# A change to a kernel

A Trainium2 kernel in raw Bass. Each change is traced through the code before it is run; then its result is given, and at the end why.

## The inputs

From the reference program:

~~~python
kernel_name = 'mk_flamingo_gated_d4_seqx_r8_8a6472'
~~~

The reference program's inputs, by name, type and shape:

~~~text
x: float32 [4, 512, 128]
ctx_1024: float32 [4, 77, 128]
mask_BxSxS2_bk0: bool [4, 512, 77]
mask_Bx1x1xS2_bf1: bool [4, 1, 1, 77]
g_xattn: float32 [4]
g_ffn: float32 [4]
L0_xattn_Wq: float32 [128, 128]
L0_xattn_bq: float32 [128]
L0_xattn_Wk: float32 [128, 128]
L0_xattn_bk: float32 [128]
L0_xattn_Wv: float32 [128, 128]
L0_xattn_bv: float32 [128]
L0_xattn_Wo: float32 [128, 128]
L0_xattn_bo: float32 [128]
L0_ffn_router_w: float32 [128, 8]
L0_ffn_router_b: float32 [8]
L0_ffn_expert_w: float32 [8, 128, 128]
L0_ffn_expert_b: float32 [8, 128]
L1_xattn_Wq: float32 [128, 128]
L1_xattn_Wk: float32 [128, 128]
L1_xattn_Wv: float32 [128, 128]
L1_xattn_gq: float32 [128]
L1_xattn_bq: float32 [128]
L1_xattn_gk: float32 [128]
L1_xattn_bk: float32 [128]
L1_xattn_gv: float32 [128]
L1_xattn_bv: float32 [128]
L1_ffn_gate_w: float32 [8, 128]
L1_ffn_wg: float32 [8, 512, 128]
L1_ffn_bg: float32 [8, 512]
L1_ffn_wi: float32 [8, 512, 128]
L1_ffn_bi: float32 [8, 512]
L1_ffn_wo: float32 [8, 128, 512]
L1_ffn_bo: float32 [8, 128]
L2_xattn_Wq: float32 [128, 1024]
L2_xattn_bq: float32 [1024]
L2_xattn_Wk: float32 [128, 1024]
L2_xattn_bk: float32 [1024]
L2_xattn_Wv: float32 [128, 1024]
L2_xattn_bv: float32 [1024]
L2_xattn_Wo: float32 [1024, 128]
L2_xattn_bo: float32 [128]
L2_ffn_g1: float32 [128]
L2_ffn_Wq: float32 [128, 128]
L2_ffn_Wdkv: float32 [128, 64]
L2_ffn_Wuk: float32 [64, 128]
L2_ffn_Wuv: float32 [64, 128]
L2_ffn_Wo: float32 [128, 128]
L2_ffn_g2: float32 [128]
L2_ffn_gate_w: float32 [128, 8]
L2_ffn_w1: float32 [8, 128, 256]
L2_ffn_w2: float32 [8, 256, 128]
L3_xattn_w_q: float32 [128, 128]
L3_xattn_b_q: float32 [128]
L3_xattn_w_k: float32 [128, 128]
L3_xattn_b_k: float32 [128]
L3_xattn_w_v: float32 [128, 128]
L3_xattn_b_v: float32 [128]
L3_xattn_w_o: float32 [128, 128]
L3_xattn_b_o: float32 [128]
L3_ffn_Wp1: float32 [128, 128]
L3_ffn_bp1: float32 [128]
L3_ffn_Wp2: float32 [128, 8]
L3_ffn_bp2: float32 [8]
L3_ffn_W1: float32 [8, 128, 256]
L3_ffn_b1: float32 [8, 256]
L3_ffn_W2: float32 [8, 256, 128]
L3_ffn_b2: float32 [8, 128]
L3_ffn_Wo: float32 [128, 128]
L3_ffn_bo: float32 [128]
~~~

## The kernel

This version passes the check below. Parts that the changes do not touch are left out, as marked.

~~~python
import numpy as np
import concourse.bass as bass
from concourse import mybir
from contextlib import ExitStack
F32 = mybir.dt.float32
BF16 = mybir.dt.bfloat16
F16 = mybir.dt.float16
I32 = mybir.dt.int32
U8 = mybir.dt.uint8
ALU = mybir.AluOpType
ACT = mybir.ActivationFunctionType
AX = mybir.AxisListType
B, S, D = 4, 512, 128
KEYS = 77
H, HD = 16, 8
HD2 = 64
P = 128
TB = S // P
NT = B * TB
HK = H * KEYS
RG = 4
GK = H // RG * KEYS
CK = B * KEYS
NC = -(-HK // P)
LAST = HK - (NC - 1) * P
# ... lines 26 to 32 left out
PIECES = 3
BANK = 512
NEG = -3.0e38
SEL = HID2 + J2 + J2 * D + 1
# ... lines 37 to 41 left out
SLOTS = NT * P * K2 // P + E - 1
EXPERT = 2 * HID1 + 2 * J1 + HID1
# ... lines 44 to 49 left out
X0, F0, X1, F1, X2, MLA, MOE, X3, F3 = range(9)
KV1 = 2
ROUNDS = {X0: 1, F0: 1, X1: 2, F1: 1, X2: 1, MLA: 2, MOE: 1, X3: 1, F3: 1}
TURNED = {X0: 1, F0: 1, X1: 2, F1: 1, X2: 1, MLA: 1, MOE: 1, X3: 1, F3: 1}
# ... lines 54 to 60 stand in the diff
KV_PS0 = {X0: 0, X1: 2, X2: 3, X3: 3 + H}
KV_SB0 = {X0: 0, X3: 2}
FOLD = {X0: 0, X1: 1, X3: 2}
WARM = {F1: 10, MLA: 18, MOE: 10, F3: 10}
# ... lines 65 to 70 stand in the diff
LAG = 5
RINGS = 3
HOLD = 4
SIGNS = 96
# ... lines 75 to 78 left out
def extra(k):
    for name, every, offset, first, count in (("keys", 16, -20, 1, B), ("queries", 16, -18, 1, B), ("values", 16, -6, 0, B),
                                              ("turn", 4, -3, 0, QUADS), ("out", 8, 15, 0, UNITS),
                                              ("mix", 16, 24, 0, B), ("write", 16, 27, 0, B)):
        n, rest = divmod(k - offset, every)
# ... lines 84 to 89 stand in the diff
READS = {e: sum(a != "write" for a, _ in EXTRAS[:n + 1]) for n, e in enumerate(EXTRAS)}
class Tile:
    def __init__(self, g, u, k):
        self.k = k
        self.n = k if g is None else g * u + k
        self.group = k // TB if g is None else (g + k // TB if u == TB else None)
    def slot(self, m):
        return self.k % m
# ... lines 98 to 114 left out
    def __init__(self, eng, sem, base=0):
        self.eng, self.sem, self.base, self.k = eng, sem, base, 0
# ... lines 117 to 120 left out
GROUPS = {
# ... lines 122 to 141 left out
def build(nc, x_in, packed, w_ffn1, w_moe, w_mla, split2, w_ffn3, rope, mask1, mask3, normed1, sums1, out):
    ctx = ExitStack()
    with ctx:
        def sb(name, shape, dt=F32):
            return ctx.enter_context(nc.sbuf_tensor(name, shape, dt))
        def sem(name):
            return ctx.enter_context(nc.semaphore(name))
        W = sb("W", [P, PACKED])
        def w(name, rows=P):
            a, n = PLACE[name]
            return W[0:rows, a:a + n]
        x = sb("x", [P, NT, D])
        FT = sb("FT", [P, B * S])
        xn_s = sb("xn_s", [P, TB, D])
        xnT_s = sb("xnT_s", [P, S])
# ... lines 157 to 160 left out
        VW = sb("VW", [P, B, NC, D])
        VBD = sb("VBD", [P, HK])
        att = sb("att", [P, 4, HK])
        PT = sb("PT", [P, 2, NC, P])
        C = sb("C", [P, B * HK])
        U = sb("U", [P, E * EXPERT])
        mask_u8 = sb("mask_u8", [P, NT * KEYS], U8)
        mask3_u8 = sb("mask3_u8", [P, CK], U8)
# ... lines 169 to 171 left out
        stats = sb("stats", [P, NT, 6])
        mv = sb("mv", [P, NT, 2])
        ve = sb("ve", [P, NT])
        msq = sb("msq", [P, NT])
# ... lines 176 to 181 stand in the diff
        rec = sb("rec", [P, TB, RG, 2])
        w_all = sb("w_all", [P, NT, E])
        w_c = sb("w_c", [P, TB, E])
# ... lines 185 to 188 left out
        wT_s = att_flat[0:E, 2 * HK:2 * HK + B * S].rearrange("e (i p) -> e i p", p=P)
        wT_c = PT[0:E, 0, 0:TB, :]
# ... lines 191 to 196 stand in the diff
        vT_s = PT[:, 0, 0:4, :].rearrange("p c n -> p (c n)")[:, 0:CK]
        kA_s = att[:, 0, 2 * CK:3 * CK]
# ... lines 199 to 264 left out
        bo3 = att_flat[:, 2 * HK + 2 * J2 * S + 6 * B * E:2 * HK + 2 * J2 * S + 6 * B * E + D]
        G3 = att_flat[:, 2 * HK + 2 * J2 * S:2 * HK + 2 * J2 * S + 6 * B * E].rearrange("p (k b e) -> p k b e", k=6, e=E)
        wide = PT[:, :, 0:E, :]
# ... lines 268 to 274 stand in the diff
        s_stats, s_aggr, s_ve, s_rstd, s_xn = map(sem, ("stats_done", "aggregated", "var_eps", "rstd_done", "normed"))
        turned, turned_sb = sem("turned"), sem("turned_copied")
        x_new = sem("x_new")
        gate_chain, exp_gate = sem("gate_chain"), sem("exp_gate")
# ... lines 279 to 284 stand in the diff
        kbd, vbd, vw_ps, vw_sb, vw_bo = map(sem, ("kbd_done", "vbd_done", "vw_ps", "vw_sb", "vw_bo"))
        fold_ps, fold_act, fold_dve = sem("fold_ps"), sem("fold_act"), sem("fold_dve")
# ... lines 287 to 301 left out
        up_ps, silu, gated, down_ps = map(sem, ("up_ps", "silu", "gated", "down_ps"))
# ... lines 303 to 310 left out
        gi_set, wo_set = sem("gi_set"), sem("wo_set")
# ... lines 312 to 319 stand in the diff
            return LAYER[s] * NT
        def wait(eng, sm, value):
            if isinstance(value, int) and value <= 0:
# ... lines 323 to 329 stand in the diff
            return bass.ds(b * TB + i, n)
        def cols(b, n=S):
            return bass.ds(b * n, n)
# ... lines 333 to 335 left out
        def heads(a):
            return a.rearrange("p (h k) -> p h k", k=KEYS)
# ... lines 338 to 345 left out
        def over_keys(a):
            return a.unsqueeze(2).to_broadcast([P, H, KEYS])
# ... lines 348 to 365 left out
        def starts(eng, s):
            if s > X0:
                eng.wait_ge(x_new, XNEW0[s])
        block = ctx.enter_context(nc.Block())
        @block.sync
        def _(sp):
            for sm, n in CREDITS:
                sp.sem_inc(sm, n)
            def load(dst, src, g):
# ... lines 375 to 389 stand in the diff
                sp.wait_ge(sent[r], 16 * len(range(r, SLOTS, SENT)))
            for b in range(B):
# ... lines 392 to 401 stand in the diff
                sp.dma_start(split2[side, b].rearrange("i p n -> p i n"), pieces).then_inc(out_done, 16)
            def stack(side, n):
                b, c = divmod(n, 4)
                sp.wait_ge((k_spilled, q_spilled)[side], 16 * (b + 1))
# ... lines 406 to 413 left out
            for n in range(QUADS):
                if n < HOLD:
                    sp.wait_ge(rows_zero, 2 * (n + 1))
                else:
                    sp.wait_ge(kq_ps, WAYS * TB * (n - HOLD + 1))
# ... lines 419 to 432 left out
        def _(pe):
            mm = pe.matmul
            ident = w("ident")
# ... lines 436 to 440 left out
            def turn(nth, rounds, rows=P, s=None, b=0):
                pe.wait_ge(s_xn, TB * rounds)
                two = s is not None and turn_bank(s, 1) != 7
                pe.wait_ge(turned_sb, nth if two else nth + 1)
                bank = 7 if s is None else turn_bank(s, b)
                for i in range(TB):
                    src = xn1[:, b * TB + i, 0:D] if s == F1 else xn_at[nth % 2][0:rows, i, :]
                    t = pe.transpose(ps[:, bank, i * rows:(i + 1) * rows], src, ident[0:rows, 0:rows])
                t.then_inc(turned, 1)
            def prepare(s, after):
                starts(pe, s)
                first = B if s == MLA else 0
                ahead = 1 if turn_bank(s, 1) != 7 else 0
                if s in WARM:
                    pe.wait_ge(turned_sb, TURN0[s] + 1)
                    keep_warm(WARM[s])
                for b in range(B + ahead):
                    if b < B:
                        if b == 0 and ahead:
                            pe.wait_ge(turned_sb, TURN0[s] + 1)
                        turn(TURN0[s] + b, ROUND0[s] + first + b + 1, s=s, b=b)
                    if after is not None and b >= ahead:
                        after(b - ahead)
            def turned_copied(s, b):
                pe.wait_ge(turned_sb, TURN0[s] + b + 2)
# ... lines 466 to 471 left out
            def weighted_bias(n, rows):
# ... lines 473 to 477 left out
                for b in range(B):
                    pe.wait_ge(wT_sb, n * B + b + 1)
                    for i in range(TB):
                        t = mm(ps[:, 2 + b, i * D:(i + 1) * D], wT_s[:, b * TB + i, :], rows, start=True, stop=True)
                    t.then_inc(wb_ps, 1)
# ... lines 483 to 507 stand in the diff
                               w("ctxT")[:, b * KEYS:(b + 1) * KEYS], w("1wkv"), start=True, stop=True)
                    t.then_inc(kv_ps, 1)
                    for r in range(KV1):
                        turn(TURN0[X1] - KV1 + r, ROUND0[X1] - KV1 + r + 1, rows=KEYS)
                    fold_values(s, ident, 0)
                else:
                    pe.wait_ge(out_sb, SLOTS)
                    pe.wait_ge(wo_set, SLOTS)
                    for u in range(FOLDS):
# ... lines 517 to 520 left out
                        rows = slice(r, r + HD2)
# ... lines 522 to 524 left out
                        mm(ps[:, u % 6, 0:CK], lhs, (kT2, kT2, vT2)[k][c][rows, :], start=True, stop=True).then_inc(fold_ps, 1)
# ... lines 526 to 536 left out
            def cross(s):
                n0 = tiles_before(s)
                def score(t):
# ... lines 540 to 552 left out
                    else:
                        for g in range(RG):
                            rows = slice(32 * g, 32 * g + 32)
# ... lines 556 to 562 left out
                def turn_probs(t):
                    pe.wait_ge(probs, t.n + n0 + 3)
                    if isinstance(t.n, int) and t.n == 0 and s != X2:
# ... lines 566 to 582 stand in the diff
                        for c in range(4 * k, min(4 * k + 4, NC)):
                            m = P if c < NC - 1 else LAST
                            q = mm(attended(s, t), PT[0:m, t.slot(2), c, :],
                                   batch(VW, t.group)[0:m, c * D:(c + 1) * D], start=(c == 0), stop=(c == NC - 1))
                    q.then_inc(attn_out, 1)
# ... lines 588 to 600 stand in the diff
                per = E * TB
                x0 = XNEW0[MOE]
                pe.wait_ge(x_new, x0)
                def chunk(c):
                    def up(u):
                        e, j = divmod(u, J2)
                        pe.wait_ge(silu, c * units + UNIT0 + u - 1)
                        mm(ps[:, u % 2, :], W1M[:, e, j * P:(j + 1) * P], FT[:, cols(c)], start=True, stop=True)\
                            .then_inc(up_ps, 1)
                    def down(u):
                        e, j = divmod(u, J2)
                        pe.wait_ge(silu, c * units + UNIT0 + u + 1)
# ... lines 613 to 617 left out
                        t.then_inc(down_ps, 1)
# ... lines 619 to 651 left out
            def routed():
# ... lines 653 to 682 left out
                for t in range(SLOTS + 2):
                    if t < SLOTS:
                        turn_rows(t)
                    if 0 <= t - 1 < SLOTS:
                        up(t - 1)
# ... lines 688 to 700 stand in the diff
                wait(pe, e0_scaled, t - 1)
# ... lines 702 to 706 left out
            pe.wait_ge(turned_sb, TURN0[F0] + B + 1)
# ... lines 708 to 710 left out
            def q1(b):
# ... lines 712 to 714 left out
                t.then_inc(q_ps, 1)
# ... lines 716 to 726 left out
            pe.wait_ge(ld["d"], 16)
            def latents(b):
                turned_copied(MLA, b)
# ... lines 730 to 736 stand in the diff
            prepare(MLA, latents)
            pe.wait_ge(mla_sb, B)
# ... lines 739 to 771 left out
            def score(step, way):
                n, g = divmod(step, WAYS)
                t, i = WAYS * step + way, TB - 1 - way
                if g == 0 and way == 0:
                    pe.wait_ge(stacked[n % HOLD], 16 * 2 * PIECES * PIECES * (n // HOLD + 1))
                wait(pe, qk_max, t - RINGS + 1)
                mm(ps[:, 2 * (t % RINGS), 0:(i + 1) * P], queries[0:STACK, n % HOLD, g, i * P:(i + 1) * P],
                   keys[0:STACK, n % HOLD, g, 0:(i + 1) * P], start=True, stop=True).then_inc(qk_ps, 1)
            def score_by_key(step, j):
# ... lines 781 to 785 left out
                rows = SIGNS + PIECES * WAYS
# ... lines 787 to 804 left out
            for k in STEPS:
# ... lines 806 to 820 left out
                if ahead:
                    score(k + LEAD, 3)
# ... lines 823 to 829 stand in the diff
                pe.wait_ge(q_sb, b + B + 1)
                if b >= 3:
                    pe.wait_ge(roped, b - 2)
                mm(ps[:, 3 + b % 3, :], w("rot"), FT[:, b * S:(b + 1) * S], start=True, stop=True).then_inc(rot_ps, 1)
            def q3(b):
                turned_copied(X3, b)
                pe.wait_ge(q_sb, b + B)
                mm(ps[:, 6, :], w("3wq"), xnT_s[:, :], start=True, stop=True).then_inc(q_ps, 1)
# ... lines 838 to 844 left out
            pe.wait_ge(turned_sb, TURN0[F3] + B + 1)
            mm(ps[:, 6, 0:B], w("wp1"), FT[:, S - 1:B * S:S], start=True, stop=True).then_inc(pol, 1)
# ... lines 847 to 871 left out
        def _(act):
            go = act.activation
            act.wait_ge(ld["a"], 16)
            go(tg[:, :], w("gates"), ACT.Tanh).then_inc(tanh_done, 1)
            def turned_copy(s, b, k, copies):
                act.wait_ge(turned, TURN0[s] + k * B + b + 2)
                for dst, scale, bias in copies:
                    if bias is not None:
                        t = go(dst, ps[:, turn_bank(s, b), :], ACT.Identity, scale=scale, bias=bias)
                    elif scale is not None:
                        t = go(dst, ps[:, turn_bank(s, b), :], ACT.Copy, scale=scale)
                    else:
                        t = go(dst, ps[:, turn_bank(s, b), :], ACT.Copy)
                t.then_inc(turned_sb, 1)
            def copy_vw(b, k0):
                vw = VW[:, b, :, :].rearrange("p c n -> p (c n)")
                go(vw[:, 0:4 * D], ps[:, k0, :], ACT.Copy)
                go(vw[:, 4 * D:8 * D], ps[:, k0 + 1, :], ACT.Copy)
                go(vw[:, 8 * D:9 * D], ps[:, k0 + 2, 0:D], ACT.Copy)
# ... lines 891 to 911 stand in the diff
                        go(dst, ps[:, 7, 0:CK], ACT.Identity, scale=gb[:, 2 + 2 * r:3 + 2 * r],
                           bias=gb[:, 3 + 2 * r:4 + 2 * r]).then_inc(turned_sb, 1)
                    fold_values(s, 0)
# ... lines 915 to 923 left out
            def cross(s, scale):
                n0 = tiles_before(s)
                k0 = 3 if s == X2 else 4
                def stage(t):
                    act.wait_ge(scores, t.n + n0 + 1)
                    q = FT[:, bass.ds(t.n * P, P)]
                    if s == X1:
                        go(qs[:, t.slot(2), :], q, ACT.Copy, scale=HD ** -0.5).then_inc(staged, 1)
                    else:
                        go(qs[:, t.slot(2), :], q, ACT.Copy).then_inc(staged, 1)
                def exponent(t):
                    act.wait_ge(shifted, t.n + n0 + 2)
                    act.wait_ge(probsT_ps, t.n * 3 + 3 * n0 + 3)
                    go(att[:, 2 + t.slot(2), :], att[:, t.slot(2), :], ACT.Exp, scale=scale).then_inc(expd, 1)
                def evacuate(t):
                    act.wait_ge(attn_out, t.n + n0 + 1)
                    for k in range(3):
                        act.wait_ge(probsT_ps, t.n * 3 + 3 * n0 + k + 7)
                        if k < 2:
                            go(PT[:, t.slot(2), 4 * k:4 * k + 4, :].rearrange("p c n -> p (c n)"), ps[:, k0 + k, :],
                               ACT.Copy).then_inc(probsT, 1)
                        else:
                            go(PT[:, t.slot(2), 8, :], ps[:, k0 + 2, 0:P], ACT.Copy)
                            go(PT[0:LAST, t.slot(2), 9, :], ps[0:LAST, k0 + 2, P:2 * P], ACT.Copy).then_inc(probsT, 1)
# ... lines 948 to 953 stand in the diff
                go(dst, src, ACT.Exp).then_inc(exp_gate, 1)
# ... lines 955 to 959 left out
            def hidden():
                units = E * J2
                with act.Fori(0, B) as c:
                    for u in range(units):
                        act.wait_ge(up_ps, c * units + UNIT0 + u + 1)
                        act.wait_ge(down_ps, c * units + UNIT0 + u + 1)
                        go(hh[:, u % 2, :], ps[:, u % 2, :], ACT.Silu).then_inc(silu, 1)
            def routed():
                def rows(j):
# ... lines 969 to 971 left out
                    go(pickedT[:, j % 2, :], ps[:, j % 2, 0:P], ACT.Copy).then_inc(got_sb, 1)
                def swish(j):
# ... lines 974 to 976 left out
                    for c in range(J1):
# ... lines 978 to 980 left out
                        go(sg1[:, k, c * P:(c + 1) * P], ps[:, 2 + 2 * k, c * P:(c + 1) * P], ACT.Silu,
                           bias=chosen1[:, k, at:at + 1]).then_inc(silu1, 1)
# ... lines 983 to 989 left out
                for t in range(SLOTS + 2):
                    if t < SLOTS:
                        rows(t)
                    if 0 <= t - 1 < SLOTS:
                        swish(t - 1)
# ... lines 995 to 1007 stand in the diff
            gate_exp(0, 3, G[:, 1, :, :], G[:, 2, :, :])
            copy_wT(0)
            def scale0(t):
# ... lines 1011 to 1013 left out
                for e in range(HALF):
                    m = go(wide[:, t % 2, e, :], ps[:, 6 * (t % 2) + e // 4, e % 4 * D:(e % 4 + 1) * D], ACT.Copy,
                           scale=w_all[:, t, e:e + 1])
# ... lines 1017 to 1026 left out
            act.wait_ge(turned_sb, TURN0[X1] + 2 * B + 1)
# ... lines 1028 to 1031 left out
            def take_projected(us):
                for u in us:
                    c = u // 2
                    act.wait_ge(kv_ps, KV_PS0[X2] + u + 1)
                    go((kT2, vT2)[u % 2][c], ps[:, u % 6, 0:CK], ACT.Identity,
                       bias=w("2b")[:, 8 + 8 * (u % 2) + c:9 + 8 * (u % 2) + c]).then_inc(ctx_sb, 1)
# ... lines 1038 to 1092 left out
            def exponent(step, j):
                n, g = divmod(step, WAYS)
                t = WAYS * step + j
                if g == 0 and j == 0:
                    wait(act, pv_ps, n - 1)
                act.wait_ge(kq_ps, t + 1)
                go(probabilities(n, g)[:, j * S:j * S + S - j * P], ps[:, 2 * (t % RINGS) + 1, 0:S - j * P], ACT.Exp)\
                    .then_inc(kq_exp, 1)
# ... lines 1101 to 1141 left out
            def result3(t):
                act.wait_ge(r3_ps, t.n + 1)
                wait(act, o3_ps, t.n)
                go(r_s[:, :, :].rearrange("p i d -> p (i d)"), ps[:, 2, :], ACT.Identity,
                   bias=sel[:, t.slot(2), SEL - 1:SEL]).then_inc(r3_sb, 1)
            skewed_loop(act, [(gelu3, 0), (result3, 1)], B, 2)
        @block.gpsimd
        def _(pool):
# ... lines 1150 to 1152 left out
            def root(n, b, var=ve, out=rstd):
                pool.wait_ge(s_ve, n + 1)
                at = slice(b * TB, (b + 1) * TB)
                tt(out[:, at], var[:, at], minus_half[:, :], ALU.pow).then_inc(s_rstd, 1)
# ... lines 1157 to 1159 left out
            def block_values(s, b):
                pool.wait_ge(vw_ps, b + FOLD[s] * B + 1)
                tt(heads(VBD_at[b % 2]), vT_s[:, b * KEYS:(b + 1) * KEYS].unsqueeze(1).to_broadcast([P, H, KEYS]),
                   over_keys(w("hm")), ALU.mult).then_inc(vbd, 1)
            def values_and_roots(s):
                starts(pool, s)
                if s == X1:
                    for r in range(KV1):
                        root(ROUND0[X1] - KV1 + r, r)
                    pool.wait_ge(turned_sb, TURN0[X1] + 1)
                else:
                    pool.wait_ge(kv_sb, KV_SB0[s] + 2)
                block_values(s, 0)
                roots(s)
                for b in range(1, B):
                    block_values(s, b)
            def cross(s):
                n0 = tiles_before(s)
                def normalize(t):
                    pool.wait_ge(recip, t.n + n0 + 1)
                    p = heads(att[:, 2 + t.slot(2), :])
# ... lines 1181 to 1189 stand in the diff
                pool.wait_ge(e0_scaled, t + 1)
                a = wide[:, t % 2, 0:HALF // 2, :]
# ... lines 1192 to 1216 left out
            for j in range(SLOTS):
                send(j)
                if j + RING < SLOTS:
# ... lines 1220 to 1226 stand in the diff
            for b in range(B):
                add_routed(b)
            roots(X2)
            cross(X2)
            starts(pool, MLA)
# ... lines 1232 to 1238 stand in the diff
                    .then_inc(rows_zero, 1)
            fill(0)
            def split(side, b, ops):
# ... lines 1242 to 1286 left out
            def spread(n):
                wait(pool, diag_set, WAYS * n - 2)
                pool.wait_ge(extra_read, read("turn", n))
                rows = slice(SIGNS, SIGNS + PIECES * WAYS)
                pool.tensor_copy(queries[rows, n % HOLD, :, :],
                                 negT[rows, :].unsqueeze(1).to_broadcast([PIECES * WAYS, WAYS, S])).then_inc(neg_set, 1)
                pool.wait_ge(neg_set, n + 1)
            def hide_later_keys(n, g):
                pool.wait_ge(kq_exp, WAYS * (WAYS * n + g + 1))
# ... lines 1296 to 1298 left out
            for k in STEPS:
# ... lines 1300 to 1305 left out
                if 0 <= k - 1 < TB * QUADS:
                    hide_later_keys(*divmod(k - 1, WAYS))
                n, rest = divmod(k + 2, 4)
                if rest == 0 and 0 <= n < QUADS:
# ... lines 1310 to 1316 stand in the diff
                                       -NEG, NEG, ALU.mult, ALU.add)
            t.then_inc(nb_set, 1)
            values_and_roots(X3)
# ... lines 1320 to 1322 left out
        def _(dve):
            v = nc.vector
            tt, ts, stt = v.tensor_tensor, v.tensor_scalar, v.scalar_tensor_tensor
            def moments(n, src, b, rms=None, rows=P):
                counted = n - (B if n >= ROUND0[MLA] + B else 0)
                for i in range(TB):
                    v.bn_stats(stats[0:rows, b * TB + i, :], src(i)).then_inc(s_stats, 1)
                dve.wait_ge(s_stats, TB * (counted + 1))
                for i in range(TB):
                    v.bn_aggr(mv[0:rows, b * TB + i, :], stats[0:rows, b * TB + i, :]).then_inc(s_aggr, 1)
# ... lines 1333 to 1335 left out
                if rms is not None:
                    tt(msq[0:rows, at], mean, mean, ALU.mult).then_inc(scratch, 1)
# ... lines 1338 to 1341 left out
            def normed(n, n_turn, src, dst, b, rms=None, rows=P):
                dve.wait_ge(s_rstd, n + 1)
                if n_turn is not None:
                    wait(dve, turned, n_turn)
                for i in range(TB):
                    k = b * TB + i
                    if rms is not None:
                        ts(dst(i), src(i), rms[0:rows, k:k + 1], None, ALU.mult).then_inc(s_xn, 1)
                    else:
                        ts(dst(i), src(i), mv[0:rows, k, 0:1], rstd[0:rows, k:k + 1], ALU.subtract, ALU.mult)\
                            .then_inc(s_xn, 1)
            def xn_of(nth, rows=P):
                return lambda i: xn_at[nth % 2][0:rows, i, :]
            def rows_of(t, b):
                return lambda i: t[:, b * TB + i, :]
# ... lines 1357 to 1359 left out
            def norm_x(s, first=0):
                moments_of_x(s, first)
                for b in range(B):
                    if s == F1:
                        normed(ROUND0[s] + b, None, rows_of(x, b), lambda i: xn1[:, b * TB + i, 0:D], b)
                    else:
                        normed(ROUND0[s] + b, TURN0[s] + b, rows_of(x, b), xn_of(TURN0[s] + b), b)
# ... lines 1367 to 1389 left out
            def cross(s):
# ... lines 1391 to 1413 left out
                def shift(t):
                    a = heads(att[:, t.slot(2), :])
                    dve.wait_ge(rowmax, t.n + n0 + 1)
                    if s in (X1, X2):
                        tt(a, a, over_keys(mx[:, t.slot(2), :]), ALU.subtract).then_inc(shifted, 1)
# ... lines 1419 to 1429 left out
                def early_moments(t):
                    if isinstance(t.n, int) and 0 <= t.n - (NT - TB) < EARLY:
                        b = t.n - (NT - TB)
                        dve.wait_ge(x_new, XNEW0[s] + (B if s == X3 else 0) + (b + 1) * TB)
                        moments(ROUND0[s + 1] + b, rows_of(x, b), b)
                def update(t):
                    dve.wait_ge(attn_out, t.n + n0 + 3)
                    xt = x[:, bass.ds(t.n, 1), :].rearrange("p t d -> p (t d)")
# ... lines 1438 to 1444 stand in the diff
                else:
# ... lines 1446 to 1580 left out
            def routed():
# ... lines 1582 to 1618 left out
                dve.wait_ge(ld["f1"], 16)
# ... lines 1620 to 1622 left out
                for j in range(SLOTS):
# ... lines 1624 to 1626 left out
                    gate_rows(j)
                    if j + 2 < SLOTS:
# ... lines 1629 to 1641 stand in the diff
            def add_experts(t):
                dve.wait_ge(e0_ps, t + 1)
# ... lines 1644 to 1725 left out
            def beside(name, n):
                if name == "out":
# ... lines 1728 to 1731 left out
                    v.reciprocal(rec[:, :, :, :].unsqueeze(4), o[:, :, :, :, HD:VE]).then_inc(m_rec, 1)
                    dve.wait_ge(m_rec, n + 1)
                    half = o_s[:, b * TB:(b + 1) * TB, c * (D // 2):(c + 1) * (D // 2)]
                    tt(half.rearrange("p i (g m d) -> p i g m d", g=WAYS, m=2), o[:, :, :, :, 0:HD],
                       rec[:, :, :, :].unsqueeze(4).to_broadcast([P, TB, WAYS, 2, HD]), ALU.mult).then_inc(extra_read, 1)
# ... lines 1737 to 1751 left out
            moments(ROUND0[MOE] + B - 1, rows_of(y, B - 1), B - 1, rms=B + 2)
            norm_y(MOE, ROUND0[MOE], rstd)
# ... lines 1754 to 1761 stand in the diff
            perb = lambda a: a.rearrange("p (b k) -> p b k", k=KEYS)
            table = lambda a: a[:, 0:KEYS].unsqueeze(1).to_broadcast([P, B, KEYS])
            c.link(v.tensor_copy(mask3_f[:, :], mask3_u8[:, :]))
# ... lines 1765 to 1768 left out
            for b in range(B):
                xb, yb = x[:, tok(b, 0, TB), :], y[:, tok(b, 0, TB), :]
                stt(xb, yb, tg[:, 6:7], xb, ALU.mult, ALU.add).then_inc(x_new, 1)
            dve.wait_ge(x_new, XNEW0[X3] + B)
# ... lines 1773 to 1775 left out
            for b in range(B):
# ... lines 1777 to 1779 left out
                tt(FT[:, cols(b)], rope_a, rope_b, ALU.add).then_inc(roped, 1)
# ... lines 1781 to 1831 left out
def _pack(i):
    f = np.float32
    ident = np.eye(P, dtype=f)
# ... lines 1835 to 1897 left out
def kernel(**inputs):
# ... lines 1899 to 1930 left out
    sums1 = nc.dram_tensor("sums1", ((K2 * NT + SLOTS) * P, D), F32, kind="Internal").ap()
# ... lines 1932 to 1936 left out
~~~

## The check

Each version is built for the chip and then run in the instruction-level simulator with its race detector on. The run must end, and the outputs must be finite and agree with the reference within bounds. A version can fail by a data race, a semaphore race, a deadlock, NaN or inf, wrong values, a read of memory that it has not written, or a refusal by the build. The simulator fills memory that was never written with NaN and refuses most reads of bytes that still belong to an earlier tile. The race detector takes semaphore waits and drains, with what follows from them, as order. Queue order serves between TensorE's matmuls and transposes, except in the row-tile case below; on another engine it does not order a compute instruction's write after an earlier compute instruction's read, whatever the distance. It also counts as data races, when nothing orders them, two engines on one PSUM bank and 32-partition quadrant, reads included; two matmuls from different row tiles of one tiling mode into one bank and quadrant; and two Pool instructions in which different Q7 cores both read or both write the same 16 partitions, the cores being counted from each operand's start partition. A wait on an engine's compute instruction covers its earlier compute instructions. Most reads of SBUF or PSUM bytes last written under another tensor's name are refused, padding included.

## Change 1, to the kernel above

~~~diff
--- before.py
+++ after.py
@@ -54,7 +54,7 @@
 def before(table, s, kv):
     return sum(B * table[i] for i in range(s)) + (kv if s > X1 else 0)
 ROUND0 = {s: before(ROUNDS, s, KV1) + (KV1 if s == X1 else 0) for s in range(9)}
-TURN0 = {s: before(TURNED, s, KV1) + (KV1 if s == X1 else 0) for s in range(9)}
+TURN0 = {s: before(TURNED, s, KV1) + (KV1 if s == X1 else 0) + (B - 1 if s == X0 else 0) for s in range(9)}
 X_NEW = {X0: NT, F0: B + NT, X1: NT, F1: 2 * B, X2: NT, MLA: B, MOE: NT * E, X3: B + NT, F3: B}
 XNEW0 = {s: 2 + sum(X_NEW[i] for i in range(s)) for s in range(10)}
 LAYER = {X0: 0, X1: 1, X2: 2, X3: 3}
@@ -65,6 +65,8 @@
 FOLDS = 3 * H
 BY_DVE = FOLDS // 3
 EARLY = 3
+HALVES = 2 * B
+PARTS = 5
 UNIT0 = 2
 UNITS, QUADS, WAYS = 2 * B, 4 * B, 4
 LEAD = 8
@@ -84,6 +86,12 @@
         if rest == 0 and first <= n < count:
             return name, n
     return None
+def side_turn(h):
+    return 2 * (h - 2) if h < 4 else 4 * (h - 3)
+def side_query(h):
+    return side_turn(h) + (1 if h < 4 else 2)
+def side_piece(p):
+    return 5 + 2 * p if p < 2 * (HALVES - 4) else 4 + 2 * (HALVES - 4) + p
 STEPS = range(-LEAD, 16 * B + 12)
 EXTRAS = [extra(k) for k in STEPS if extra(k) is not None]
 NTH = {e: n for n, e in enumerate(EXTRAS)}
@@ -176,6 +184,7 @@
         rstd = sb("rstd", [P, NT])
         rrms = sb("rrms", [P, NT])
         minus_half = sb("minus_half", [P, TB])
+        offset = sb("offset", [P, NT])
         mx = sb("mx", [P, 2, H])
         rs = sb("rs", [P, 2, H])
         ri = sb("ri", [P, 2, H])
@@ -191,6 +200,7 @@
         G = att[:, :, :].rearrange("p a n -> p (a n)")[:, 0:12 * NT * E].rearrange("p (k t e) -> p k t e", k=12, e=E)
         xn_at = (xn_s, PT[:, 1, 4:8, :])
         VBD_at = (VBD[:, :], att[:, 3, :])
+        VBD0_at = VBD_at + (C[:, HK:2 * HK], C[:, 2 * HK:3 * HK])
         mask3_f = att[:, 1, 0:CK]
         KBD_rows = KBD[:, :, :].rearrange("p b n -> p (b n)")
         kT_s = att[:, 0, 0:CK]
@@ -268,7 +278,7 @@
         hsum = PT[:, :, E, :]
         ps = ctx.enter_context(nc.psum_tensor("ps", [P, 8, BANK], F32))
         flat = ps[:, :, :].rearrange("p b n -> p (b n)")
-        ld = {g: sem(f"loaded_{g}") for g in list(GROUPS) + ["x", "f1", "moe", "mla", "f3", "rope", "m1", "m3"]}
+        ld = {g: sem(f"loaded_{g}") for g in list(GROUPS) + ["f1", "moe", "f3", "rope"]}
         consts = sem("consts")
         tanh_done = sem("tanh_done")
         bf_done = sem("bf_done")
@@ -279,6 +289,7 @@
         router_ps = sem("router_ps")
         w_ready, wT_ps, wT_sb, wb_ps = sem("w_ready"), sem("wT_ps"), sem("wT_sb"), sem("wb_ps")
         q_ps, q_sb = sem("q_ps"), sem("q_sb")
+        side_ps, side_sb, offset_set = sem("side_ps"), sem("side_sb"), sem("offset_set")
         rot_ps, rope_chain, roped = sem("rot_ps"), sem("rope_chain"), sem("roped")
         y_set, nb_set, mneg_set, scratch = sem("y_set"), sem("nb_set"), sem("mneg_set"), sem("scratch")
         kv_ps, kv_sb, kv_chain = sem("kv_ps"), sem("kv_sb"), sem("kv_chain")
@@ -312,8 +323,8 @@
         gi_ps, silu1, gated1, out_ps, out_sb = sem("gi_ps"), sem("silu1"), sem("gated1"), sem("out_ps"), sem("out_sb")
         sent = [sem(f"sent{r}") for r in range(SENT)]
         sum_made = sem("sum_made")
-        summed = [sem(f"summed{b}") for b in range(B)]
-        CREDITS = [(turned, 1), (turned_sb, 1), (vw_ps, 2), (vw_sb, 1), (up_ps, 2), (silu, 2), (down_ps, 4),
+        rows_in = [sem(f"rows_in{b}") for b in range(B)]
+        CREDITS = [(turned, B), (turned_sb, B), (q_ps, B - 1), (q_sb, B - 1), (vw_ps, 4), (vw_sb, 3), (up_ps, 2), (silu, 2), (down_ps, 4),
                    (x_new, 2), (scores, 2), (scores_read, 1), (shifted, 1), (expd, 2), (probs, 2), (probsT_ps, 6),
                    (probsT, 3), (attn_out, 2)]
         def tiles_before(s):
@@ -323,7 +334,7 @@
                 return
             eng.wait_ge(sm, value)
         def fold_bank(s, b):
-            return 4 if s != X2 and b >= 2 else 0
+            return 4 if s == X0 or s != X2 and b >= 2 else 0
         def turn_bank(s, b):
             return 5 if s in (X0, F0, F1, MOE) and b % 2 == 1 else 7
         def tok(b, i, n=1):
@@ -375,15 +386,17 @@
                 sp.dma_start(dst, src).then_inc(ld[g], 16)
             a, z = WIDTH["a"]
             load(W[:, a:z], packed[:, a:z], "a")
-            load(x[:, :, :], x_in.rearrange("(t p) d -> p t d", p=P), "x")
+            for b in range(B):
+                sp.dma_start(x[:, b * TB:(b + 1) * TB, :], x_in[b * S:(b + 1) * S, :].rearrange("(t p) d -> p t d", p=P))\
+                    .then_inc(rows_in[b], 16)
             for g in "bcde":
                 a, z = WIDTH[g]
                 load(W[:, a:z], packed[:, a:z], g)
                 if g == "b":
                     load(mask_u8[:, :].rearrange("p (t k) -> p t k", k=KEYS),
-                         mask1.bitcast(U8).rearrange("(t p k) -> p t k", p=P, k=KEYS), "m1")
+                         mask1.bitcast(U8).rearrange("(t p k) -> p t k", p=P, k=KEYS), "b")
                     load(U[:, :], w_ffn1, "f1")
-            load(mask3_u8[:, :], mask3, "m3")
+            load(mask3_u8[:, :], mask3, "e")
             sp.wait_ge(rows_set, 2)
             sp.dma_start(normed1.rearrange("(t p) d -> p t d", p=P), xn1[:, :, :]).then_inc(xn_out, 16)
             for r in range(SENT):
@@ -392,10 +405,10 @@
                 for a in range(K2):
                     rows = bass.ds(a * NT * P + b * S, S)
                     sp.dma_start(back[a][:, b * TB:(b + 1) * TB, :],
-                                 sums1[rows, :].rearrange("(t p) d -> p t d", p=P)).then_inc(summed[b], 16)
+                                 sums1[rows, :].rearrange("(t p) d -> p t d", p=P)).then_inc(rows_in[b], 16)
             sp.wait_ge(x_new, XNEW0[X2])
             load(U[:, 0:2 * E * HID2], w_moe, "moe")
-            load(U[:, 11264:11264 + 2 * P + WAYS], w_mla, "mla")
+            load(U[:, 11264:11264 + 2 * P + WAYS], w_mla, "moe")
             def spill(side, b):
                 done, pieces, out_done = ((k_split, k_pieces, k_spilled), (q_split, q_pieces, q_spilled))[side]
                 sp.wait_ge(done, b + 1)
@@ -483,25 +496,28 @@
             def fold_values(s, wo, b):
                 n = FOLD[s] * B + b
                 pe.wait_ge(vbd, n + 1)
-                pe.wait_ge(vw_sb, n + 1)
+                pe.wait_ge(vw_sb, n + (3 if s == X0 else 1))
                 for c in range(NC):
                     m = P if c < NC - 1 else LAST
-                    t = mm(ps[0:m, fold_bank(s, b) + c // 4, (c % 4) * D:(c % 4 + 1) * D], VBD_at[b % 2][:, c * P:c * P + m], wo,
-                           start=True, stop=True)
+                    to = ps[0:m, fold_bank(s, b) + c // 4, (c % 4) * D:(c % 4 + 1) * D]
+                    t = mm(to, VBD_at[b % 2][:, c * P:c * P + m], wo, start=True, stop=s != X0 or c > 0)
+                    if s == X0 and c == 0:
+                        t = mm(to, ident, w("0bo"), start=False, stop=True)
                 t.then_inc(vw_ps, 1)
             def keys_values(s):
                 if s != X2:
                     starts(pe, s)
                 if s in (X0, X3):
                     l = LAYER[s]
-                    pe.wait_ge(ld["a" if s == X0 else "e"], 16)
+                    pe.wait_ge(*((ld["a"], 16) if s == X0 else (ld["e"], 32)))
                     mm(ps[:, 0, 0:CK], w(f"{l}wk"), w("ctxT"), start=True, stop=True).then_inc(kv_ps, 1)
                     mm(ps[:, 1, 0:CK], w(f"{l}wv"), w("ctxT"), start=True, stop=True).then_inc(kv_ps, 1)
                     pe.wait_ge(kv_sb, KV_SB0[s] + 2)
                     if s == X3:
                         mm(ps[:, 2, 0:CK], w("rot"), kT_s, start=True, stop=True).then_inc(kv_ps, 1)
                         pe.wait_ge(kv_chain, 3)
-                    fold_values(s, w(f"{l}wo"), 0)
+                    if s == X3:
+                        fold_values(s, w("3wo"), 0)
                 elif s == X1:
                     for b in range(B):
                         t = mm(ps[0:KEYS, b // 2, (b % 2) * 2 * D:(b % 2 + 1) * 2 * D],
@@ -566,17 +582,21 @@
                         pe.wait_ge(vw_sb, (FOLD[s] + 1) * B + 1)
                     for k in range(3):
                         pe.wait_ge(probsT, t.n * 3 + 3 * n0 + k + 1)
+                        if s == X0 and k == 1 and 1 <= t.n <= 2 * PARTS:
+                            pe.wait_ge(side_sb, side_piece(t.n - 1) + 1)
                         for c in range(4 * k, min(4 * k + 4, NC)):
                             m = P if c < NC - 1 else LAST
                             q = pe.transpose(ps[0:m, (3 if s == X2 else 4) + k, (c % 4) * P:(c % 4 + 1) * P],
                                              att[:, 2 + t.slot(2), c * P:c * P + m], ident)
                         q.then_inc(probsT_ps, 1)
-                    if isinstance(t.n, int) and t.n == 0 and s in (X0, X3):
-                        pe.wait_ge(vw_bo, {X0: 1, X3: 3}[s])
+                    if isinstance(t.n, int) and t.n == 0 and s == X3:
+                        pe.wait_ge(vw_bo, 2)
                 def late_fold(t):
                     if s != X2 and isinstance(t.n, int) and t.n + 2 < B:
                         fold_values(s, ident if s == X1 else w(f"{LAYER[s]}wo"), t.n + 2)
                 def product(t):
+                    if s == X0 and t.n in (0, 2 * TB, 3 * TB):
+                        pe.wait_ge(side_sb, side_piece(PARTS * (t.n // TB - 1) - 1) + 1 if t.n else side_query(3) + 1)
                     pe.wait_ge(x_new, t.n + XNEW0[s] + (B if s == X3 else 0) - (1 if s == X2 else 0))
                     for k in range(3):
                         pe.wait_ge(probsT, t.n * 3 + 3 * n0 + k + 4)
@@ -588,13 +608,15 @@
                 if s != X2:
                     pe.wait_ge(kbd, FOLD[s] + 1)
                 if s == X2:
-                    pe.wait_ge(vw_bo, 2)
-                else:
+                    pe.wait_ge(vw_bo, 1)
+                elif s != X0:
                     pe.wait_ge(vw_sb, FOLD[s] * B + 3)
                 if s == X2:
                     pe.wait_ge(bf_done, 2)
                 if s == X3:
                     pe.wait_ge(nb_set, 1)
+                if s == X0:
+                    return score, product, turn_probs
                 skewed_loop(pe, [(score, 0), (late_fold, 0), (product, 3), (turn_probs, 2)], NT, TB if s == X2 else NT)
             def experts():
                 units = E * J2
@@ -688,13 +710,58 @@
                     if 0 <= t - 2 < SLOTS:
                         down(t - 2)
             keys_values(X0)
-            def q0(b):
-                turned_copied(X0, b)
-                mm(ps[:, 6, :], w("0wq"), xnT_s[:, :], start=True, stop=True).then_inc(q_ps, 1)
-            prepare(X0, q0)
-            fold_values(X0, w("0wo"), 1)
-            cross(X0)
-            pe.wait_ge(ld["b"], 16)
+            def half_of(h):
+                return ps[:, 7 if h < 4 else 6, 0:2 * P]
+            def turn_half(h):
+                pe.wait_ge(s_xn, 2 * h + 2)
+                pe.wait_ge(side_sb, side_turn(h))
+                for i in range(2):
+                    t = pe.transpose(half_of(h)[:, i * P:(i + 1) * P], xn_s[:, 2 * (h % 2) + i, :], ident)
+                t.then_inc(side_ps, 1)
+            def query_half(h):
+                pe.wait_ge(side_sb, side_query(h))
+                mm(half_of(h), w("0wq"), xnT_s[:, h % 2 * 2 * P:(h % 2 + 1) * 2 * P], start=True, stop=True).then_inc(side_ps, 1)
+            def fold_piece(p):
+                b = 2 + p // PARTS
+                pe.wait_ge(vbd, b + 1)
+                for i in range(2):
+                    c = 2 * (p % PARTS) + i
+                    m = P if c < NC - 1 else LAST
+                    to = ps[0:m, 5, i * D:(i + 1) * D]
+                    t = mm(to, VBD0_at[b][:, c * P:c * P + m], w("0wo"), start=True, stop=c > 0)
+                    if c == 0:
+                        t = mm(to, ident, w("0bo"), start=False, stop=True)
+                t.then_inc(side_ps, 1)
+            def first_cross():
+                score, product, turn_probs = cross(X0)
+                for k in range(NT + 3):
+                    if k < NT:
+                        score(Tile(None, NT, k))
+                    if k in (0, 1):
+                        if k == 1:
+                            query_half(2)
+                        fold_values(X0, w("0wo"), k)
+                        turn_half(k + 2)
+                    elif k == 2:
+                        query_half(3)
+                    if 0 <= k - 3 < NT:
+                        product(Tile(None, NT, k - 3))
+                    if 0 <= k - 3 < 2 * (HALVES - 4):
+                        h = 4 + (k - 3) // 2
+                        if k % 2:
+                            turn_half(h)
+                        else:
+                            query_half(h)
+                    if 0 <= k - 3 < 2 * PARTS:
+                        fold_piece(k - 3)
+                    if 0 <= k - 2 < NT:
+                        turn_probs(Tile(None, NT, k - 2))
+            starts(pe, X0)
+            turn(TURN0[X0], ROUND0[X0] + 1, s=X0, b=0)
+            turned_copied(X0, 0)
+            mm(ps[:, 6, :], w("0wq"), xnT_s[:, :], start=True, stop=True).then_inc(q_ps, 1)
+            first_cross()
+            pe.wait_ge(ld["b"], 32)
             prepare(F0, lambda b: route(F0, b, w("0rw")))
             weighted_bias(0, w("0eb", E))
             def experts0(t):
@@ -730,7 +797,7 @@
                 wait(pe, mla_sb, b)
                 mm(ps[0:LAT, 6, :], w("mwd"), FT[:, cols(b)], start=True, stop=True).then_inc(mla_ps, 1)
                 if b == 0:
-                    pe.wait_ge(ld["mla"], 16)
+                    pe.wait_ge(ld["moe"], 32)
                     mm(ps[:, 4, :], w_q, FT[:, cols(0)], start=True, stop=True).then_inc(first_ps, 1)
                 elif b == 1:
                     mm(ps[:, 5, :], w_uk, c_s[0:LAT, cols(0)], start=True, stop=True).then_inc(first_ps, 1)
@@ -823,7 +890,7 @@
                 if now:
                     score_by_key(k, 2)
             prepare(MOE, lambda b: route(MOE, b, w("mgw")))
-            pe.wait_ge(ld["moe"], 16)
+            pe.wait_ge(ld["moe"], 32)
             experts()
             keys_values(X3)
             def rotate(b):
@@ -891,21 +958,22 @@
                 return go(vw[0:LAST, 9 * D:10 * D], ps[0:LAST, k0 + 2, D:2 * D], ACT.Copy)
             def fold_values(s, b):
                 n = b + FOLD[s] * B
-                act.wait_ge(vw_ps, n + 3)
+                act.wait_ge(vw_ps, n + (5 if s == X0 else 3))
                 copy_vw(b, fold_bank(s, b)).then_inc(vw_sb, 1)
             def keys_values(s):
                 if s != X2:
                     starts(act, s)
                 if s in (X0, X3):
                     b_ = w(f"{LAYER[s]}b")
-                    act.wait_ge(ld["a" if s == X0 else "e"], 16)
+                    act.wait_ge(*((ld["a"], 16) if s == X0 else (ld["e"], 32)))
                     act.wait_ge(kv_ps, KV_PS0[s] + 1)
                     go(kT_s, ps[:, 0, 0:CK], ACT.Identity, bias=b_[:, 1:2]).then_inc(kv_sb, 1)
                     act.wait_ge(kv_ps, KV_PS0[s] + 2)
                     go(vT_s, ps[:, 1, 0:CK], ACT.Identity, bias=b_[:, 2:3]).then_inc(kv_sb, 1)
-                    fold_values(s, 0)
+                    if s == X3:
+                        fold_values(s, 0)
                 elif s == X1:
-                    act.wait_ge(ld["b"], 16)
+                    act.wait_ge(ld["b"], 32)
                     gb = w("1gb")
                     for r, dst in enumerate((kT_s, vT_s)):
                         act.wait_ge(turned, TURN0[X1] - KV1 + r + 2)
@@ -948,6 +1016,8 @@
                 def late_fold(t):
                     if s != X2 and isinstance(t.n, int) and t.n + 2 < B:
                         fold_values(s, t.n + 2)
+                if s == X0:
+                    return stage, evacuate, exponent
                 skewed_loop(act, [(stage, 0), (evacuate, 3), (exponent, 1), (late_fold, 0)], NT, TB)
             def gate_exp(n, chain, src, dst):
                 act.wait_ge(gate_chain, chain)
@@ -995,13 +1065,64 @@
                     if 0 <= t - 2 < SLOTS:
                         weigh(t - 2)
             keys_values(X0)
-            for b in range(B):
-                turned_copy(X0, b, 0, [(xnT_s[:, :], None, None)])
-                act.wait_ge(q_ps, b + 1)
-                go(FT[:, cols(b)], ps[:, 6, :], ACT.Identity, bias=w("0b")[:, 0:1]).then_inc(q_sb, 1)
-            fold_values(X0, 1)
+            def half_of(h):
+                return ps[:, 7 if h < 4 else 6, 0:2 * P]
+            def normed_half(h):
+                if h == 2:
+                    act.wait_ge(offset_set, 1)
+                for i in range(2):
+                    k = 2 * h + i
+                    go(xn_s[:, 2 * (h % 2) + i, :], x[:, k, :], ACT.Identity, scale=rstd[:, k:k + 1],
+                       bias=offset[:, k:k + 1]).then_inc(s_xn, 1)
+            def turned_half(h):
+                act.wait_ge(side_ps, side_turn(h) + 1)
+                go(xnT_s[:, h % 2 * 2 * P:(h % 2 + 1) * 2 * P], half_of(h), ACT.Copy).then_inc(side_sb, 1)
+            def queries_half(h):
+                act.wait_ge(side_ps, side_query(h) + 1)
+                go(FT[:, 2 * h * P:2 * (h + 1) * P], half_of(h), ACT.Identity, bias=w("0b")[:, 0:1]).then_inc(side_sb, 1)
+            def folded_piece(p):
+                act.wait_ge(side_ps, side_piece(p) + 1)
+                b, c = 2 + p // PARTS, 2 * (p % PARTS)
+                side = ps[:, 5, 0:2 * D]
+                if c + 2 < NC:
+                    go(VW[:, b, c:c + 2, :].rearrange("p c n -> p (c n)"), side, ACT.Copy).then_inc(side_sb, 1)
+                else:
+                    go(VW[:, b, c, :], side[:, 0:D], ACT.Copy)
+                    go(VW[0:LAST, b, c + 1, :], side[0:LAST, D:2 * D], ACT.Copy).then_inc(side_sb, 1)
+            def first_cross():
+                stage, evacuate, exponent = cross(X0, HD ** -0.5)
+                for k in range(-1, NT + 3):
+                    if k + 1 < NT:
+                        stage(Tile(None, TB, k + 1))
+                    if k == -1:
+                        normed_half(2)
+                        normed_half(3)
+                    if k in (1, 2):
+                        queries_half(k + 1)
+                    if k == 3:
+                        act.wait_ge(vbd, B)
+                    if 0 <= k - 3 < NT:
+                        evacuate(Tile(None, TB, k - 3))
+                    if 0 <= k - 1 < NT:
+                        exponent(Tile(None, TB, k - 1))
+                    if k in (0, 1):
+                        fold_values(X0, k)
+                        turned_half(k + 2)
+                    if 0 <= k - 3 < 2 * (HALVES - 4):
+                        h = 4 + (k - 3) // 2
+                        if k % 2:
+                            turned_half(h)
+                        else:
+                            queries_half(h)
+                    if 0 <= k - 3 < 2 * PARTS:
+                        folded_piece(k - 3)
+                    if k in (2, 4, 6, 8):
+                        normed_half(k // 2 + 3)
+            turned_copy(X0, 0, 0, [(xnT_s[:, :], None, None)])
+            act.wait_ge(q_ps, B)
+            go(FT[:, cols(0)], ps[:, 6, :], ACT.Identity, bias=w("0b")[:, 0:1]).then_inc(q_sb, 1)
             act.wait_ge(q_sb, B)
-            cross(X0, HD ** -0.5)
+            first_cross()
             starts(act, F0)
             for b in range(B):
                 turned_copy(F0, b, 0, [(FT[:, cols(b)], None, None)])
@@ -1181,9 +1302,18 @@
                     tt(p, p, over_keys(ri[:, t.slot(2), :]), ALU.mult).then_inc(probs, 1)
                 skewed_loop(pool, [(normalize, 0)], NT, TB)
             pool.wait_ge(ld["a"], 16)
-            values_and_roots(X0)
+            root(ROUND0[X0], 0)
+            pool.wait_ge(s_xn, TB)
+            pool.wait_ge(kv_sb, KV_SB0[X0] + 2)
+            for b in range(B):
+                tt(heads(VBD0_at[b]), vT_s[:, b * KEYS:(b + 1) * KEYS].unsqueeze(1).to_broadcast([P, H, KEYS]),
+                   over_keys(w("hm")), ALU.mult).then_inc(vbd, 1)
+                if b == 0:
+                    root(ROUND0[X0] + 1, 1)
+                    root(ROUND0[X0] + 2, 2)
+                    root(ROUND0[X0] + 3, 3)
             cross(X0)
-            pool.wait_ge(ld["m1"], 16)
+            pool.wait_ge(ld["b"], 32)
             pool.tensor_scalar(C[:, 0:NT * KEYS], mask_u8[:, :], 1.0e9, -1.0e9, ALU.mult, ALU.add).then_inc(mneg_set, 1)
             roots(F0)
             def sum0(t):
@@ -1220,7 +1350,7 @@
                     pick(j + RING)
             def add_routed(b):
                 at = slice(b * TB, (b + 1) * TB)
-                pool.wait_ge(summed[b], 32)
+                pool.wait_ge(rows_in[b], 48)
                 tt(back[0][:, at, :], back[0][:, at, :], back[1][:, at, :], ALU.add).then_inc(sum_made, 1)
                 pool.wait_ge(sum_made, b + 1)
                 tt(x[:, at, :], x[:, at, :], back[0][:, at, :], ALU.add).then_inc(x_new, 1)
@@ -1232,7 +1362,7 @@
             roots(MLA)
             for b in range(B):
                 root(ROUND0[MLA] + B + b, b, msq, rrms)
-            pool.wait_ge(ld["mla"], 16)
+            pool.wait_ge(ld["moe"], 32)
             def fill(r):
                 pool.memset(queries[:, r, :, :], 0.0).then_inc(rows_zero, 1)
                 pool.tensor_copy(keys[:, r, :, :], chosen_row.unsqueeze(2).to_broadcast([P, WAYS, S]))\
@@ -1310,7 +1440,7 @@
                     spread(n)
             starts(pool, MOE)
             roots(MOE)
-            pool.wait_ge(ld["m3"], 16)
+            pool.wait_ge(ld["e"], 32)
             for b in range(B):
                 t = pool.tensor_scalar(heads(nb3[:, b, :]),
                                        mask3_u8[:, b * KEYS:(b + 1) * KEYS].unsqueeze(1).to_broadcast([P, H, KEYS]),
@@ -1438,7 +1568,7 @@
                     stt(xt, attended(s, t), tg[:, LAYER[s]:LAYER[s] + 1], xt, ALU.mult, ALU.add)\
                         .then_inc(x_new, 1)
                 def late_bias(t):
-                    if s in (X0, X3) and isinstance(t.n, int) and t.n == 1:
+                    if s == X3 and isinstance(t.n, int) and t.n == 1:
                         add_output_bias(s)
                 if s in (X1, X2):
                     steps = [(add_to_scores, 0), (total, 1), (largest, 0), (invert, 1), (shift, 0)]
@@ -1629,13 +1759,19 @@
                         take_gi(j + 2)
             dve.wait_ge(ld["a"], 16)
             v.tensor_copy(identb[:, :], w("ident")).then_inc(bf_done, 1)
-            dve.wait_ge(ld["x"], 16)
-            norm_x(X0)
+            dve.wait_ge(rows_in[0], 16)
+            moments(ROUND0[X0], rows_of(x, 0), 0)
             block_keys(X0)
+            normed(ROUND0[X0], None, rows_of(x, 0), xn_of(TURN0[X0]), 0)
+            for b in range(1, B):
+                dve.wait_ge(rows_in[b], 16)
+                moments(ROUND0[X0] + b, rows_of(x, b), b)
+            dve.wait_ge(s_rstd, ROUND0[X0] + B)
+            stt(offset[:, TB:NT], mv[:, TB:NT, 0], -1.0, rstd[:, TB:NT], ALU.mult, ALU.mult).then_inc(offset_set, 1)
             dve.wait_ge(tanh_done, 1)
             cross(X0)
             starts(dve, F0)
-            dve.wait_ge(ld["b"], 16)
+            dve.wait_ge(ld["b"], 32)
             norm_x(F0, EARLY)
             gate(F0, 0, 0, tg[:, 4:5])
             add_weighted_bias(0)
@@ -1754,8 +1890,7 @@
             gate(MOE, 2, TOP1 + TOP2, None)
             experts()
             starts(dve, X3)
-            dve.wait_ge(ld["e"], 16)
-            dve.wait_ge(ld["m3"], 16)
+            dve.wait_ge(ld["e"], 32)
             dve.wait_ge(ld["rope"], 16)
             dve.wait_ge(kv_ps, KV_PS0[X3] + 3)
             c = Chain(dve, kv_chain)
~~~

### Trace

1. The hunks, in order.
 - `TURN0[X0]` becomes 3; constants `HALVES`=8 and `PARTS`=5; index functions `side_turn`, `side_query`, `side_piece`.
 - New SBUF tensor `offset`. `VBD0_at` adds C[HK:2HK] and C[2HK:3HK].
 - `ld` loses x, mla, m1, m3. `side_ps`, `side_sb`, `offset_set` are added, and `rows_in[b]` replaces `summed[b]`.
 - Credits: turned and turned_sb 4, q_ps and q_sb 3, vw_ps 4, vw_sb 3. `fold_bank` for X0 is 4.
 - SP loads x in four DMAs and merges mask1 into "b", mask3 into "e", w_mla into "moe".
 - PE: the output bias is folded by a matmul, and `first_cross` has halves in banks 7 and 6 and pieces in bank 5. ACT mirrors it, with `normed_half`.
 - Pool writes four VBD buffers. DVE normalizes only batch 0 and makes `offset`. The `vw_bo` thresholds fall by one.

2. Credits. X0 now does one turn, one q matmul into q_ps and two `fold_values`. turned: 4+1=5, against 1+4=5 before. q_ps: 3+1=4. vw_ps: 4+2=6, as 2+4. vw_sb: 3+2=5, as 1+4. Later layers see the same bases. The turn has nth=3: it waits `turned_sb` 3, uses `xn_at[1]`, and DVE writes `xn_of(TURN0[X0])`, the same buffer. `turned_copied` waits 5 and the ACT copy waits turned 5; both are reachable.

3. Side indices. PE order: k=0 turn(2)=0; k=1 query(2)=1, turn(3)=2; k=2 query(3)=3; k=3 turn(4)=4, piece 0=5; k=4 query(4)=6, piece 1=7; k=10 query(7)=18, piece 7=19; k=11 piece 8=20; k=12 piece 9=21. The functions give 0,1,2,3,4,5,6,7,18,19,20,21. ACT issues the same order: at k=1 `queries_half(2)` precedes `turned_half(3)`, and the rest follow.

4. Can the halves in bank 6 and pieces in bank 5 meet the transposed probabilities in banks 4 to 6? At k=3 `product(0)` waits probsT 4, 5, 6, so all evacuations of tile 0 are done before `turn_half(4)` writes bank 6. `turn_probs(1)` then waits `side_sb >= side_piece(0)+1` = 6 before its bank 5 and 6 writes, which covers index 4 too. At k=12, tile 10 waits 22. The next half or piece follows that wait on the PE queue, so bank 5 is also free for the next piece. Closed.

5. Bank 7. `turn_half(3)` waits side_sb 2, after the copy of query 2. `product(0)` waits `side_query(3)+1` = 4, so the last ACT read of bank 7 precedes any product; the line of `attended` is left out, but bank 7 is safe either way. Folds 0 and 1 share banks 4 to 6: fold 1 waits vw_sb 4, and `turn_probs(0)` waits 5. The q matmul's bank 6 is read by ACT before `act.wait_ge(q_sb, B)`, then `stage(0)` raises `staged`, on which `score` depends in left-out lines.

6. ACT writes FT in `queries_half` and reads it in `stage` with no wait on side_sb by ACT. Is that read ordered? `stage(4)` waits scores 5, so score(2); PE waited side_sb 2 at step 1, so query copy 2 has landed. `stage(6)`: score(4) follows `product(0)`'s wait for 4. `stage(8)`: score(6) follows the wait for 8, and query 4 is index 6. `stage(10)`: score(8) after 12, index 10. `stage(12)`: score(10) after 16, index 14. `stage(14)`: score(12) after 21, index 18. Every one closes transitively.

7. xn_s and xnT_s reuse. `normed_half(4)` at k=2 overwrites slots 0 and 1 after `turned_half(2)` waited side_ps 1. Half 7 at k=8 comes after `turned_half(5)` at k=5. `turned_half(4)` overwrites xnT_s columns after `queries_half(2)` waited side_ps 2. s_xn: DVE gives 4, ACT 12; ACT starts after `offset_set`, which a later DVE instruction raises, so counts 4 and 2h+2 are unambiguous.

8. `offset`: DVE waits s_rstd 4 and computes -mean*rstd for tiles 4 to 15; ACT reads only k≥4. The mean chain runs through s_ve, Pool and s_rstd. Rows of x: DVE waited every `rows_in[b]` before `offset_set`. `update(14)` writes x after attn_out, which follows `turn_half(7)` and its s_xn wait, so ACT's reads are over.

9. vT_s lives in PT slot 0, which `evacuate(0)` overwrites at k=3. The line `if k == 3: act.wait_ge(vbd, B)` closes it. `exponent(1)` writes att[3], the second VBD buffer, at k=2, after ACT's fold 1 waited vw_ps 6. The two C buffers lie past HK, and the later mask write covers C[0:1232] only.

10. Deadlock with `stage` one tile earlier. ACT step k waits score(k-1), whose predecessor PE step k-2 needs evac(k-5), exponent(k-4) and piece(k-5), all from ACT steps up to k-2. At the start: Pool root 0, DVE normed, vbd 1, the other roots, offset_set, `normed_half(2)`. No cycle appears.

11. Fold values. For c=0 the group is start=True, then ident times "0bo" with start=False, closed before c=1 sets first_mm. The Trainium skill on PSUM says that first_mm clears the bank's bits, not its data, so chunk 0 survives. Piece 4 has c=8: `c + 2 < NC` is 10<10, false, so 80 rows are copied. Products at tiles 8 and 12 wait 14 and 22. The packing of "0bo" and the old `add_output_bias` are left out.

12. Merged loads: waits of 32 need both DMAs whole; the skill on DMA says only the full count shows landing. `rows_in` reaches 48 after two later DMAs, far behind DVE's wait for 16. Three new semaphores stand against four removed; `offset` adds 64 bytes of data.

13. No fault is found. The riskiest new access is the shared use of banks 5 and 6, closed by `side_piece(t.n - 1) + 1` and the product's probsT waits. Left-out lines, notably the "0bo" layout and any remaining 16-waits, hold the residue. The forecast is a pass.

Verdict before the run: it passes the check (chance of passing: 84 in 100).

### Result

The version passed the check. It also gave the right result on a Trainium2 chip.

## Why change 1 passed

A near version deadlocked:

~~~text
DeadlockException: Deadlock detected!
simulate(): machine quiescent with 20 timeline(s) still parked — deadlock:
  Core 0: PE waits for ACT, ACT waits for PE.
  The program has branches, so an instruction said to be still to come may never run.
  Core 0: PE is stuck at I-913 (Matmult, kernel.py:589): side_sb (Sem130) is 20 and must be >= 22. ACT I-6588 (Activation, kernel.py:1088) would add 1, but ACT 
~~~

From that version to this one:

~~~diff
--- before.py
+++ after.py
@@ -92,5 +92,5 @@
     return side_turn(h) + (1 if h < 4 else 2)
 def side_piece(p):
-    return 5 + 2 * p if p < 2 * (HALVES - 4) else 5 + 2 * (HALVES - 4) + p
+    return 5 + 2 * p if p < 2 * (HALVES - 4) else 4 + 2 * (HALVES - 4) + p
 STEPS = range(-LEAD, 16 * B + 12)
 EXTRAS = [extra(k) for k in STEPS if extra(k) is not None]
~~~

Most fragile is the shared numbering of `side_ps` and `side_sb`. PE and ACT both wait on counts from `side_piece`, so each value must equal the true issue order. While p<8, each k emits one half operation and one piece, so pieces take 5, 7, …, 19. From p=8 the halves are used up, so pieces 8 and 9 must take 20 and 21. The line `4 + 2 * (HALVES - 4) + p` gives exactly that.

The near version's `5 + ...` gives 21 and 22. At k=11 PE issues `fold_piece(8)`, the 21st increment of `side_ps`. ACT's `act.wait_ge(side_ps, side_piece(p) + 1)` then asks 22 of `side_ps`, which stands at 21, so piece 8 is not copied and `side_sb` stays at 20. PE's `turn_probs(9)` asks `side_piece(8) + 1` = 22 of `side_sb`. The message shows that: 20, must be >= 22. The next piece lies behind PE's wait, so neither moves. ACT's half of the cycle is cut off in the message and follows from the code.

The deciding rule comes from the code: a threshold may not exceed the increments that can be issued before it.

The trace in hindsight. The forecast was right. Step 3 decided it: its list ends "18,19,20,21", matching the issue order on PE and ACT. Steps 4 and 10 add the waits, 22 for tile 10 and piece(k-5) ready by ACT step k-2.

Steps 5 and 11 rested partly on left-out lines: the body of `attended`, the path from `staged` to `score`, the packing of "0bo" and the old `add_output_bias`. The passing run settles these for the check, and the correct output on the chip supports them there.

To carry over. When two engines share a counting semaphore whose thresholds come from a piecewise index formula, list the issue order across the point where one stream ends, and compare the first index after it on both sides.
